# A change to a kernel

A Trainium2 kernel in raw Bass. Each change is traced through the code before it is run; then its result is given, and at the end why.

## The inputs

From the reference program:

~~~python
kernel_name = 'mk_sandwich_d2_jaxref_r8_1e046e'
~~~

The reference program's inputs, by name, type and shape:

~~~text
L0_attn_x: float32 [2, 512, 256]
L0_attn_wq: float32 [256, 256]
L0_attn_wk: float32 [64, 256]
L0_attn_wv: float32 [64, 256]
L0_attn_wo: float32 [256, 256]
L0_ffn_W1: float32 [1024, 256]
L0_ffn_W2: float32 [256, 1024]
L0_ffn_W3: float32 [1024, 256]
L1_attn_Wk: float32 [256, 256]
L1_attn_bk: float32 [256]
L1_attn_Wv: float32 [256, 256]
L1_attn_bv: float32 [256]
L1_attn_Wr: float32 [256, 256]
L1_attn_br: float32 [256]
L1_attn_Wo: float32 [256, 256]
L1_attn_bo: float32 [256]
L1_attn_tmk: float32 [256]
L1_attn_tmv: float32 [256]
L1_attn_tmr: float32 [256]
L1_attn_u: float32 [256]
L1_attn_w: float32 [256]
L1_ffn_gate_w: float32 [256, 32]
L1_ffn_wg: float32 [32, 256, 96]
L1_ffn_wu: float32 [32, 256, 96]
L1_ffn_wd: float32 [32, 96, 256]
L1_ffn_sg: float32 [256, 704]
L1_ffn_su: float32 [256, 704]
L1_ffn_sd: float32 [704, 256]
L1_ffn_seg: float32 [256, 1]
~~~

## The kernel

This version passes the check below. Parts that the changes do not touch are left out, as marked.

~~~python
from contextlib import ExitStack, contextmanager
import numpy as np
import concourse.bass as bass
from concourse import mybir
F32 = mybir.dt.float32
F32R = mybir.dt.float32r
BF16 = mybir.dt.bfloat16
U32 = mybir.dt.uint32
ALU = mybir.AluOpType
ACT = mybir.ActivationFunctionType
AX = mybir.AxisListType
P = 128
D = 256
DC = D // P
B, T = 2, 512
N = B * T
TILES = N // P
TPB = T // P
NKV, GQ, HD = 8, 4, 8
NG = B * NKV
HID = 1024
HC = HID // P
E, TOPK, F, SF = 32, 4, 96, 704
MC = -(-(E * F + SF) // P)
PLACES = 4
RW = 34
TMR, TMK, TMV, UK, WD, BK, BV, BR = range(8)
MIXES = (TMK, TMV, TMR)
LN_EPS = 1e-5
QUANT_EPS = 1e-5
MASKED = -1e30
class Chain:
    def __init__(self, eng, sem):
        self.eng, self.sem, self.n, self.off = eng, sem, 0, 0
    def step(self, ins):
        ins.then_inc(self.sem, 1)
        self.n += 1
        return ins
    def settle(self):
        self.eng.wait_ge(self.sem, self.off + self.n)
    @contextmanager
    def loop(self, count, per):
        before = self.n
        with self.eng.Fori(0, count) as i:
            self.off = i * per
            yield i
            assert self.n - before == per, (self.n - before, per)
        self.off, self.n = 0, before + count * per
def need(eng, sem, value):
    if not isinstance(value, int) or value > 0:
        eng.wait_ge(sem, value)
def sandwich_kernel(nc, x, consts, wq, wk, wv, wo, w1, w3, w2, mix_w, vecs, bo, route_w, moe_w,
                    select, out):
    ctx = ExitStack()
    with ctx:
        def sem(name):
            return ctx.enter_context(nc.semaphore(name))
        at = [(nc.sbuf_base + 31) // 32 * 32]
        SIZE = {F32: 4, F32R: 4, BF16: 2, U32: 4}
        def sb(name, shape, dt):
            size = int(np.prod(shape[1:])) * SIZE[dt]
            t = nc.alloc_sbuf_tensor_at(name, shape, dt, offset=at[0])
            at[0] += (size + 31) // 32 * 32
            assert at[0] <= nc.sbuf_usable_end, (name, at[0])
            return t
        xa = sb("xa", [P, TILES, D], F32)
        xb = sb("xb", [P, TILES, D], F32)
        ident = sb("ident", [P, P], F32)
# ... lines 69 to 97 left out
        def place(start, *wanted):
            at[0] = start
            made = [sb(*w) for w in wanted]
            return made, at[0]
# ... lines 102 to 105 left out
        (probs, v_now, o_cols), end = place(
            stage, ("probs", [P, 2, 10, T], F32), ("v_now", [P, 2, TPB, 32], F32),
            ("o_cols", [P, 2, T], F32))
# ... lines 109 to 113 left out
        (xn0, cols0_hi, cols0_lo, w2b, wraw, qf), end = place(
            stage, ("xn0", [P, TPB, D], F32), ("cols0_hi", [P, DC, N], F32R),
            ("cols0_lo", [P, DC, N], F32R), ("w2b", [P, HC, D], F32),
            ("wraw", [P, 4, DC * D], F32), ("qf", [P, DC, T], F32))
# ... lines 118 to 126 left out
        (w1raw, w3raw), _ = place(half_q - 2 * DC * HID * 4, ("w1raw", [P, DC, HID], F32),
                                  ("w3raw", [P, DC, HID], F32))
        (cols_hi, cols_lo, rows, rwhi, rwlo, sg, hf, select_sb), end = place(
            half_q, ("cols_hi", [P, DC, N], F32R), ("cols_lo", [P, DC, N], F32R),
            ("rows", [P, TILES, D], F32), ("rwhi", [P, 4, DC, D], F32R),
            ("rwlo", [P, 4, DC, D], F32R), ("sg", [P, 2, T], F32), ("hf", [P, 2, T], F32),
            ("select_sb", [P, MC * P], BF16))
        assert end <= stage
        (rwraw,), _ = place(half_q + 4 * DC * N * 4, ("rwraw", [P, 4, DC, D], F32))
        (h_hi, h_lo), end = place(stage, ("h_hi", [P, 2, T], F32R), ("h_lo", [P, 2, T], F32R))
        mixing = end
        (xT, mix, mixed, m_hi, m_lo, ct, iota), end = place(
            mixing, ("xT", [P, DC, T + 8], F32), ("mix", [P, DC, T], F32),
            ("mixed", [P, 2, DC, T], F32), ("m_hi", [P, 3, DC, T], F32R),
            ("m_lo", [P, 3, DC, T], F32R), ("ct", [P, N], BF16),
            ("iota", [P, E], F32))
        (gate_hi, gate_lo, bo_sb), end = place(
            end, ("gate_hi", [P, DC, RW], F32R), ("gate_lo", [P, DC, RW], F32R),
            ("bo_sb", [P, D], F32))
        (logits, top8, topi, topf, wtop, wsum, comb, eq, cb), end = place(
            end, ("logits", [P, TILES, RW], F32), ("top8", [P, TILES, 8], F32),
            ("topi", [P, TILES, 8], U32), ("topf", [P, TILES, 8], F32),
            ("wtop", [P, TILES, TOPK + 1], F32), ("wsum", [P, TILES, 2], F32),
            ("comb", [P, TPB, E + 1], F32), ("eq", [P, TPB, E], F32), ("cb", [P, TPB, P], BF16))
        (gate_raw,), end = place(end, ("gate_raw", [P, DC, RW], F32))
        (decay, gain), _ = place(mixing, ("decay", [P, DC, T], F32), ("gain", [P, DC, T], F32))
        (num, den), _ = place(mixing + DC * (T + 8 + T) * 4, ("num", [P, DC, T], F32),
                              ("den", [P, DC, T], F32))
        (mraw,), _ = place(wsg_at, ("mraw", [P, PLACES, 3 * D], F32))
        (mslot_hi, mslot_lo), end = place(region, ("mslot_hi", [P, PLACES, 3 * D], F32R),
                                          ("mslot_lo", [P, PLACES, 3 * D], F32R))
        assert end <= half_q
        ps = ctx.enter_context(nc.psum_tensor("ps", [P, 8, 512], F32))
        q_dram = nc.dram_tensor("q_parts_scratch", (3, D, N), BF16).ap()
        k_dram = nc.dram_tensor("k_parts_scratch", (3, 3 * NKV * HD, N), BF16).ap()
# ... lines 162 to 245 left out
        proj_r = sem("receptance_projection_done")
        k_read = sem("key_projection_read")
        decay_done = sem("decay_ready")
        gain_done = sem("gain_ready")
        v_read = sem("value_projection_read")
        wkv_done = sem("wkv_ready")
        wkv_hi = sem("wkv_hi_ready")
        wkv_lo = sem("wkv_lo_ready")
        z_biased = sem("z_biased")
        route_mm = sem("routing_logits_done")
        route_ex = sem("routing_exponent_ready")
        route_exp = sem("routing_exp_done")
        route_rows = sem("routing_rows_ready")
        route_t = sem("routing_transposed")
        route_cols = sem("routing_cols_ready")
        m_loaded = [sem(f"expert_chunk_loaded_{i}") for i in range(PLACES)]
        m_hi_ready = sem("expert_hi_ready")
        m_lo_ready = sem("expert_lo_ready")
        bc_full = sem("routing_broadcast_done")
        t_done = sem("hidden_product_done")
        s_out = sem("out_stored")
        UNITS = ([(3, h, 1) for h in range(4)] + [(2, h, 1) for h in range(4)]
                 + [(1, 0, 2), (1, 2, 2), (0, 0, 2), (0, 2, 2)])
        PIECES = ([[(0, h, 0)] for h in range(4)] + [[(1, h, 0), (3, h, 384)] for h in range(4)]
                  + [[(2, 0, 0), (2, 1, 256)], [(2, 2, 0), (2, 3, 256)]])
        WHERE = {(t, h): (u, c) for u, pieces in enumerate(PIECES) for t, h, c in pieces}
        SLOTS = NG + 4
        MT_AT, MROW_AT, OT_AT, DIV_AT, PV_AT, OC_AT = 3, 5, 1, 3, 7, 9
        FIRST, PAIRS = 4, 4
        def slots(eng, body, per=None):
            for n in range(FIRST):
                body(n, n % 2, n // 2)
            with (eng.Fori(0, PAIRS) if per is None else eng.loop(PAIRS, per)) as i:
                body(i * 2 + FIRST, 0, i + FIRST // 2)
                body(i * 2 + (FIRST + 1), 1, i + FIRST // 2)
            for n in range(FIRST + 2 * PAIRS, SLOTS):
                body(n, n % 2, n // 2)
        def has(n, lag):
            return not isinstance(n, int) or 0 <= n - lag < NG
        def col_bank(turn, b, k):
            return k if b == 0 and turn < 2 else 4 + 2 * b + k
        TURNS = {(0, 0): 0, (1, 0): 1, (0, 1): 2, (1, 1): 3, (3, 0): 4, (3, 1): 5}
        ALL_TURNS = {(0, 0): 0, (1, 0): 1, (0, 1): 2, (1, 1): 3, (2, 0): 4, (3, 0): 5,
                     (2, 1): 6, (3, 1): 7}
        NORMS = [(0, 0), (0, 1), (1, 0), (2, 0), (1, 1), (2, 1), (3, 0), (3, 1)]
        SCAN_AT, OUT_AT, COL_AT, ROUTE_AT = 3, 13, 16, 17
        SCAN_STEPS = [(0, 0), (1, 0), (0, 1), (0, 2), (0, 3), (1, 1), (1, 2), (1, 3)]
        def z_bank(part, b):
            return 2 if part == 0 and b == 0 else 4 + 2 * b
        def z_tile(part, b, t):
            return ps[:, z_bank(part, b) + t // 2, (t % 2) * D:(t % 2 + 1) * D]
        block = ctx.enter_context(nc.Block())
        @block.sync
        def _(sp):
            for b in range(B):
                sp.dma_start(xa[:, b * TPB:(b + 1) * TPB, :],
                             x_rows[:, b * TPB:(b + 1) * TPB, :]).then_inc(s_x[b], 16)
                if b == 0:
                    sp.dma_start(ident[:], consts[:, 0:P]).then_inc(s_const, 16)
            for n, w in enumerate((wq, wk, wv, wo)):
                cols = w.shape[1]
                sp.dma_start(wraw[:, n, 0:DC * cols],
# ... lines 308 to 311 left out
            def spill(b):
                sp.wait_ge(k_split, b + 1)
                for i in range(3):
                    rows_i = slice(i * NKV * HD, (i + 1) * NKV * HD)
                    sp.dma_start(
                        k_dram[:, rows_i, b * T:(b + 1) * T].rearrange("j r t -> r j t"),
                        kparts[b][:, :, :]).then_inc(k_spilled, 16)
                sp.wait_ge(q_split, DC * (b + 1))
                for i in range(3):
                    sp.dma_start(
                        q_dram[i, :, b * T:(b + 1) * T].rearrange("(m p) t -> p m t", p=P),
                        qparts[b][:, i, :, :]).then_inc(q_spilled, 16)
            def load_k(b):
                sp.wait_ge(k_spilled, 48 * (b + 1))
                if b == 0:
                    sp.wait_ge(s_ready, 3)
                for j in range(3):
                    sp.dma_start(
                        k_all[24 * j:24 * j + 24, b * NKV * T:(b + 1) * NKV * T]
                        .rearrange("r (k t) -> r k t", k=NKV),
                        k_dram[j, :, b * T:(b + 1) * T]
                        .rearrange("(r k) t -> r k t", k=NKV)).then_inc(k_in[b], 16)
            def load_q(g, par, turn):
                need(sp, q_in[par], turn * 48)
                for j in range(3):
                    sp.dma_start(
                        q_all[24 * j:24 * j + 24, bass.ds(g * (GQ * T), GQ * T)]
                        .rearrange("r (h t) -> r h t", h=GQ),
                        q_dram[:, :, bass.ds(g // NKV * T, T)]
                        .rearrange("i (d h) t -> (i d) h t", d=HD)
                        [:, bass.ds(g % NKV * GQ, GQ), :]).then_inc(q_in[par], 16)
# ... lines 343 to 382 left out
            def load_chunk(v, place):
                if not isinstance(v, int) or v >= PLACES:
                    sp.wait_ge(m_lo_ready, v - (PLACES - 1))
                elif v == 2:
                    sp.wait_ge(down_done, B * HC)
                sp.dma_start(mraw[:, place, :],
                             moe_w[bass.ds(v % MC, 1)].rearrange("o p f -> p (o f)"))\
                    .then_inc(m_loaded[place], 16)
# ... lines 391 to 401 left out
        def _(pool):
# ... lines 403 to 411 left out
            def power(n):
                b = n if n < 2 else NORMS[n // 2 - 1][1] if n < 14 else n - 14
                h = slice(b * TPB, (b + 1) * TPB)
                pool.wait_ge(ln_var, n + 1)
                pool.tensor_tensor(rstd[:, h], ve[:, h], halfneg[:, h], ALU.pow)\
                    .then_inc(ln_rstd, 1)
# ... lines 418 to 443 left out
            def await_units(g, k, count):
                need(pool, st_exp, g * 10 + count)
                chain.step(pool.tensor_tensor(waited[:, k:k + 1], zero[:, :, 0], zero[:, :, 0],
                                              ALU.add))
            def hide(par, first, last, column, width):
                tiles = probs[:, par, first:last, :].rearrange("p u (b c) -> p (u b) c", c=width)
                tiles = tiles[:, :, column:column + P]
                pool.affine_select(
                    out=tiles, in_=tiles, compare_op=ALU.is_ge, fill=0.0, base=0,
                    pattern=[[0, GQ], [1, P]], channel_multiplier=-1).then_inc(hidden, 1)
# ... lines 454 to 497 left out
            pool.wait_ge(pv_done, NG)
            pool.tensor_copy(rwhi[:, :, :, :], rwraw[:, :, :, :]).then_inc(rw_hi, 1)
            pool.wait_ge(rw_hi, 1)
            pool.tensor_tensor(rwlo[:, :, :, :], rwraw[:, :, :, :], rwhi[:, :, :, :].bitcast(F32),
# ... lines 502 to 508 left out
            def mix_low(b, q):
                for k in range(DC):
                    pool.wait_ge(mix_hi, (3 * b + q) * DC + k + 1)
                    pool.tensor_tensor(m_lo[:, q, k, :], mixed[:, (3 * b + q) % 2, k, :],
                                       m_hi[:, q, k, :].bitcast(F32), ALU.subtract)\
                        .then_inc(mix_lo, 1)
            def chunk_low(v, place):
                pool.wait_ge(m_hi_ready, v + 1)
                pool.tensor_tensor(mslot_lo[:, place, :], mraw[:, place, :],
                                   mslot_hi[:, place, :].bitcast(F32), ALU.subtract)\
                    .then_inc(m_lo_ready, 1)
# ... lines 520 to 547 left out
        def _(dve):
            chain = Chain(dve, s_dve)
            def rows_of_batch(b):
                h = slice(b * TPB, (b + 1) * TPB)
                dve.wait_ge(ln_rstd, b + 1)
                chain.step(dve.scalar_tensor_tensor(nmr[:, h], mv[:, h, 0], -1.0, rstd[:, h],
                                                    ALU.mult, ALU.mult))
                chain.settle()
                if b >= 1:
                    dve.wait_ge(tr_done, 2 * b)
                for t in range(TPB):
                    u = b * TPB + t
                    dve.tensor_scalar(xn0[:, t, :], xa[:, u, :], rstd[:, u:u + 1], nmr[:, u:u + 1],
                                      ALU.mult, ALU.add).then_inc(ln_rows, 1)
            def cols_low(b):
                cs = slice(b * T, (b + 1) * T)
                for k in range(DC):
                    dve.wait_ge(hi_done, 2 * b + k + 1)
                    dve.tensor_tensor(cols0_lo[:, k, cs], ps[:, 2 * b + k, :],
                                      cols0_hi[:, k, cs].bitcast(F32), ALU.subtract)\
                        .then_inc(lo_done, 1)
# ... lines 569 to 581 left out
            for n in range(4):
                cols = DC * (64 if n in (1, 2) else D)
                dve.tensor_reduce(asum[:, n:n + 1], wraw[:, n, 0:cols], AX.X, ALU.add,
                                  apply_absolute_value=True).then_inc(s_abs, 1)
            cols_low(0)
            rows_of_batch(1)
# ... lines 588 to 607 left out
            def split_three(dst, src, done):
                chain.step(dve.tensor_copy(dst(0), src))
                chain.settle()
                chain.step(dve.tensor_tensor(src, src, dst(0), ALU.subtract))
                chain.settle()
                chain.step(dve.tensor_copy(dst(1), src))
                chain.settle()
                dve.tensor_tensor(dst(2), src, dst(1), ALU.subtract).then_inc(done, 1)
# ... lines 616 to 621 left out
            def statistics(b, source):
                for t in range(TPB):
                    chain.step(dve.bn_stats(st6[:, b * TPB + t, :], source(t)))
                chain.settle()
                for t in range(TPB):
                    chain.step(dve.bn_aggr(mv[:, b * TPB + t, :], st6[:, b * TPB + t, :]))
                chain.settle()
            def out_stats(part, b):
                h = slice(b * TPB, (b + 1) * TPB)
                if part % 2 == 0:
                    dve.wait_ge(z_done, part + b + 1)
                elif part == 1:
                    dve.wait_ge(down_done, HC * (b + 1))
                else:
                    dve.wait_ge(down_done, HC * B + MC * (b + 1))
                if part == 2:
                    for pair in range(2):
                        dve.tensor_tensor(
                            rows[:, b * TPB + 2 * pair:b * TPB + 2 * pair + 2, :],
                            ps[:, z_bank(part, b) + pair, :].rearrange("p (t d) -> p t d", t=2),
                            bo_sb[:, :].unsqueeze(1).to_broadcast((P, 2, D)), ALU.add)\
                            .then_inc(z_biased, 1)
                    dve.wait_ge(z_biased, 2 * b + 2)
                    statistics(b, lambda t: rows[:, b * TPB + t, :])
                else:
                    statistics(b, lambda t: z_tile(part, b, t))
                if part == 0:
                    dve.tensor_scalar(ve[:, h], mv[:, h, 1], so2[:, 0:1], LN_EPS,
                                      ALU.mult, ALU.add).then_inc(ln_var, 1)
                else:
                    dve.tensor_scalar(ve[:, h], mv[:, h, 1], LN_EPS, None, ALU.add)\
                        .then_inc(ln_var, 1)
# ... lines 654 to 675 left out
            def in_apply(part, b):
                new = (xb, xa)[part % 2]
                h = slice(b * TPB, (b + 1) * TPB)
                dve.wait_ge(ln_rstd, 2 * NORMS.index((part, b)) + 4)
                chain.step(dve.scalar_tensor_tensor(nmr[:, h], mv[:, h, 0], -1.0, rstd[:, h],
                                                    ALU.mult, ALU.mult))
                chain.settle()
                for t in range(b * TPB, (b + 1) * TPB):
                    dve.tensor_scalar(rows[:, t, :], new[:, t, :], rstd[:, t:t + 1],
                                      nmr[:, t:t + 1], ALU.mult, ALU.add).then_inc(rows_ready, 1)
            def split_low(turn, b):
                for k in range(DC):
                    dve.wait_ge(cols_h, DC * TURNS[turn, b] + k + 1)
                    dve.tensor_tensor(cols_lo[:, k, b * T:(b + 1) * T],
                                      ps[:, col_bank(turn, b, k), :],
                                      cols_hi[:, k, b * T:(b + 1) * T].bitcast(F32),
                                      ALU.subtract).then_inc(cols_l, 1)
            def slot(n, par, pair):
                for u, (qt, h0, nh) in enumerate(UNITS):
                    if has(n, 0):
# ... lines 696 to 700 left out
                        dve.tensor_reduce(
                            negm[:, par, qt, h0:h0 + nh],
                            ps[:, u % 4, 0:nh * w].rearrange("p (h t) -> p h t", h=nh),
                            AX.X, ALU.max, negate=True).then_inc(s1_read, 1)
                    if u == 2 and has(n, 2):
                        g = n - 2
# ... lines 707 to 755 left out
            def mixes(b, q):
                for k in range(DC):
                    n = (3 * b + q) * DC + k
                    dve.wait_ge(mix_tmp, n + 1)
                    if n >= 2 * DC:
                        dve.wait_ge(mix_lo, n - 2 * DC + 1)
                    dve.scalar_tensor_tensor(
                        mixed[:, (3 * b + q) % 2, k, :], xT[:, k, 1:T + 1],
                        vec[:, MIXES[q], k:k + 1], mix[:, k, :], ALU.mult, ALU.add)\
                        .then_inc(mix_done, 1)
            def read_keys(b):
                dve.wait_ge(mix_done, 3 * (b + 1) * DC)
                for m in range(DC):
                    dve.wait_ge(proj_k, 2 * b + m + 1)
                    dve.tensor_scalar(decay[:, m, :], ps[:, 4 + 2 * b + m, :], ubk[:, m:m + 1],
                                      vec[:, WD, m:m + 1], ALU.add, ALU.max).then_inc(k_read, 1)
                    dve.tensor_scalar(gain[:, m, :], ps[:, 4 + 2 * b + m, :], ubw[:, m:m + 1],
                                      0.0, ALU.add, ALU.min).then_inc(k_read, 1)
            def scan(b, m, step):
                if step == 0:
                    dve.wait_ge(gain_done, 2 * b + m + 1)
                    dve.wait_ge(mix_lo, 3 * (b + 1) * DC)
                    dve.wait_ge(proj_v, 2 * b + m + 1)
                    dve.scalar_tensor_tensor(num[:, m, :], ps[:, 4 + 2 * b + m, :],
                                             vec[:, BV, m:m + 1], gain[:, m, :], ALU.add,
                                             ALU.mult).then_inc(v_read, 1)
                    chain.step(dve.tensor_tensor_scan(den[:, m, :], decay[:, m, :],
                                                      gain[:, m, :], 0.0, ALU.mult, ALU.add))
                    dve.wait_ge(v_read, 2 * b + m + 1)
                    chain.step(dve.tensor_tensor_scan(num[:, m, :], decay[:, m, :],
                                                      num[:, m, :], 0.0, ALU.mult, ALU.add))
                    chain.settle()
                elif step < 3:
                    part = slice((step - 1) * T // 2, step * T // 2)
                    chain.step(dve.reciprocal(gain[:, m, part], den[:, m, part]))
                else:
                    chain.settle()
                    chain.step(dve.tensor_tensor(num[:, m, :], num[:, m, :], gain[:, m, :],
                                                 ALU.mult))
                    chain.settle()
                    dve.wait_ge(proj_r, 2 * b + m + 1)
                    dve.scalar_tensor_tensor(den[:, m, :], ps[:, 4 + 2 * b + m, :],
                                             vec[:, BR, m:m + 1], num[:, m, :], ALU.add,
                                             ALU.mult).then_inc(wkv_done, 1)
                    dve.wait_ge(wkv_hi, 2 * b + m + 1)
                    dve.tensor_tensor(cols_lo[:, m, b * T:(b + 1) * T], den[:, m, :],
                                      cols_hi[:, m, b * T:(b + 1) * T].bitcast(F32),
                                      ALU.subtract).then_inc(wkv_lo, 1)
            def start_columns(b):
                if b >= 1:
                    dve.wait_ge(wkv_lo, DC * b)
                dve.memset(xT[:, :, 0:1], 0.0).then_inc(xt_zero, 1)
            dve.wait_ge(pv_done, NG)
            start_columns(0)
            for u in range(B * HC - 2):
# ... lines 811 to 828 left out
                if u == 13:
                    scan(0, 0, 0)
                    scan(0, 1, 0)
            for m, step in SCAN_STEPS[2:]:
                scan(0, m, step)
            start_columns(1)
# ... lines 835 to 839 left out
            out_stats(1, 1)
            split_low(3, 0)
            out_apply(1, 1)
            in_apply(1, 1)
            def route_top(b):
                h = slice(b * TPB, (b + 1) * TPB)
                dve.wait_ge(route_mm, b + 1)
                chain.step(dve.tensor_copy(
                    logits[:, h, :],
                    ps[:, 4 + 2 * b, 0:TPB * RW].rearrange("p (t c) -> p t c", c=RW)))
                chain.settle()
                for t in range(b * TPB, (b + 1) * TPB):
                    chain.step(dve.max(top8[:, t, :], logits[:, t, 0:E]))
                chain.settle()
                for t in range(b * TPB, (b + 1) * TPB):
                    chain.step(dve.max_index(topi[:, t, :], top8[:, t, :], logits[:, t, 0:E]))
                chain.step(dve.tensor_tensor(
                    wtop[:, h, 0:TOPK], top8[:, h, 0:TOPK],
                    top8[:, h, 0:1].to_broadcast((P, TPB, TOPK)), ALU.subtract))
# ... lines 859 to 862 left out
            def route_weights(b):
                h = slice(b * TPB, (b + 1) * TPB)
                dve.wait_ge(route_exp, b + 1)
                dve.wait_ge(route_ex, b + 1)
# ... lines 867 to 906 left out
            def keep_route(b):
                dve.wait_ge(route_t, b + 1)
                dve.tensor_copy(ct[:, b * T:(b + 1) * T],
                                ps[:, 5 + 2 * b, 0:T // 2].bitcast(BF16)).then_inc(route_cols, 1)
# ... lines 911 to 927 left out
                dve.wait_ge(down_done, u - 1)
                dve.tensor_tensor(h_lo[:, par, :], hf[:, par, :], h_hi[:, par, :].bitcast(F32),
                                  ALU.subtract).then_inc(h_lo_done, 1)
            for v in range(MC):
                expert_unit(v, v % 4, v % 2)
                if v < 2:
                    mixes(1, v + 1)
                if v == 1:
                    read_keys(1)
                if SCAN_AT <= v < SCAN_AT + 8:
                    scan(1, *SCAN_STEPS[v - SCAN_AT])
                if v == OUT_AT:
                    out_stats(2, 1)
                if v == OUT_AT + 1:
                    out_apply(2, 1)
                if v == OUT_AT + 2:
                    in_apply(2, 1)
                if v == COL_AT:
                    split_low(3, 1)
                if v == ROUTE_AT:
                    route_top(1)
                if v == ROUTE_AT + 1:
                    route_weights(1)
                if v == ROUTE_AT + 2:
                    route_split(1)
                if v == ROUTE_AT + 4:
                    keep_route(1)
            for v in range(MC, MC + 2):
# ... lines 956 to 964 left out
        def _(act):
# ... lines 966 to 970 left out
            for b in range(B):
                cs = slice(b * T, (b + 1) * T)
                for k in range(DC):
                    act.wait_ge(tr_done, 2 * b + k + 1)
                    act.copy(cols0_hi[:, k, cs], ps[:, 2 * b + k, :]).then_inc(hi_done, 1)
            act.wait_ge(s_scale, 1)
            for b in range(B):
                act.wait_ge(kv_mm, 2 * b + 1)
                if b >= 1:
                    act.wait_ge(k_split, b)
                act.copy(kf[:, :], ps[0:64, 2 * b, :]).then_inc(k_scaled, 1)
                for m in range(DC):
                    act.wait_ge(q_mm, 2 * b + m + 1)
# ... lines 984 to 994 left out
            act.wait_ge(butterfly, 1)
            act.copy(w2hi[:, :, :], w2b[:, :, :]).then_inc(butterfly, 1)
            def split_high(turn, b):
                for k in range(DC):
                    act.wait_ge(cols_full, DC * ALL_TURNS[turn, b] + k + 1)
                    act.copy(cols_hi[:, k, b * T:(b + 1) * T], ps[:, col_bank(turn, b, k), :])\
                        .then_inc(cols_h, 1)
            def shift(part, b):
                new = (xb, xa)[part % 2]
                if part < 3:
                    act.wait_ge(rows_ready, (NORMS.index((part, b)) + 1) * TPB)
                for t in range(b * TPB, (b + 1) * TPB):
                    if part == 3:
                        act.wait_ge(z_read, 3 * TILES + t + 1)
                    ins = act.activation(new[:, t, :], new[:, t, :], ACT.Identity,
                                         bias=nmrz[:, t:t + 1])
                ins.then_inc(x_new, 1)
            def slot(n, par, pair):
                for u in range(10):
# ... lines 1014 to 1020 left out
                    if u == OC_AT and has(n, 3):
# ... lines 1022 to 1025 left out
                        need(act, ot_full, g - 1)
                        act.copy(o_cols[:, par ^ 1, :], ps[:, 7, :]).then_inc(o_copied, 1)
                if isinstance(n, int) and n == 0:
                    act.wait_ge(w2_mm, HC // 2)
# ... lines 1030 to 1032 left out
                    act.wait_ge(w2_hi_done, 1)
                    act.copy(w2hi[:, :, :], w2a[:, :, :]).then_inc(w2_hi_done, 1)
                if isinstance(n, int) and n in (14, 15):
                    raw, hi = ((w1raw, w1hi), (w3raw, w3hi))[n - 14]
                    act.wait_ge(s_post[n - 14], 16 * DC)
                    act.copy(hi[:, :, :], raw[:, :, :]).then_inc(w13_hi, 1)
                if isinstance(n, int) and n == 16:
                    split_high(0, 0)
# ... lines 1041 to 1044 left out
            def silu(u, bank, par):
                act.wait_ge(up_g, u + 1)
                act.activation(sg[:, par, :], ps[:, bank, :], ACT.Silu).then_inc(silu_done, 1)
            def high(u, par):
                act.wait_ge(mul_done, u + 1)
                need(act, down_done, u - 1)
                act.copy(h_hi[:, par, :], hf[:, par, :]).then_inc(h_hi_done, 1)
            def columns(b):
                act.wait_ge(xt_zero, b + 1)
                for k in range(DC):
                    act.wait_ge(cols_full, DC * ALL_TURNS[2, b] + k + 1)
                    act.copy(xT[:, k, 1:T + 1], ps[:, col_bank(2, b, k), :]).then_inc(xt_ready, 1)
            def mixes(b, q):
                act.wait_ge(xt_ready, 2 * b + 2)
                at = (3 * b + q) % 2
                first = (3 * b + q) * DC
                for k in range(DC):
                    need(act, mix_done, first + k - 1)
                    act.mul(mix[:, k, :], xT[:, k, 0:T], omt[:, q, k:k + 1]).then_inc(mix_tmp, 1)
                if b >= 1:
                    act.wait_ge([proj_k, proj_v, proj_r][q], DC * b)
                for k in range(DC):
                    act.wait_ge(mix_done, first + k + 1)
                    if MIXES[q] == TMR:
                        act.activation(mixed[:, at, k, :], mixed[:, at, k, :], ACT.Silu)\
                            .then_inc(mix_silu, 1)
                        act.wait_ge(mix_silu, DC * b + k + 1)
                    act.copy(m_hi[:, q, k, :], mixed[:, at, k, :]).then_inc(mix_hi, 1)
            def exponents(b):
                for m in range(DC):
                    act.wait_ge(k_read, 4 * b + 2 * m + 2)
                    act.activation(decay[:, m, :], decay[:, m, :], ACT.Exp,
                                   bias=nwd[:, m:m + 1], scale=-1.0).then_inc(decay_done, 1)
                    act.activation(gain[:, m, :], gain[:, m, :], ACT.Exp).then_inc(gain_done, 1)
            def wkv_high(b, m):
                act.wait_ge(wkv_done, 2 * b + m + 1)
                act.copy(cols_hi[:, m, b * T:(b + 1) * T], den[:, m, :]).then_inc(wkv_hi, 1)
            def chunk_high(v, place, turn):
                act.wait_ge(m_loaded[place], turn * 16 + 16)
                need(act, down_done, v + (B * HC - PLACES + 1) if not isinstance(v, int)
                     else max(v - PLACES, -2) + 1 + B * HC)
                act.copy(mslot_hi[:, place, :], mraw[:, place, :]).then_inc(m_hi_ready, 1)
            for u in range(B * HC - 2):
                par = u % 2
# ... lines 1089 to 1104 left out
            for u in range(B * HC - 2, B * HC):
                act.wait_ge(mul_done, u - 1)
                silu(u, 2 * (u % 2), u % 2)
            wkv_high(0, 0)
            wkv_high(0, 1)
            for u in range(B * HC - 2, B * HC):
                high(u, u % 2)
            chunk_high(0, 0, 0)
            chunk_high(1, 1, 0)
            split_high(3, 0)
            columns(1)
            def route(b):
                h = slice(b * TPB, (b + 1) * TPB)
                act.wait_ge(route_ex, b + 1)
                act.activation(wtop[:, h, :], wtop[:, h, :], ACT.Exp).then_inc(route_exp, 1)
            route(0)
            mixes(1, 0)
            shift(2, 0)
            shift(1, 1)
            def expert(u, r, par):
                act.wait_ge(mul_done, u - 1)
                silu(u, (3 * r) % 4, par)
                high(u, par)
            for v in range(MC):
                expert(v + HC * B, v % 4, v % 2)
                chunk_high(v + 2, (v + 2) % PLACES, (v + 2) // PLACES)
                if v < 2:
                    mixes(1, v + 1)
                if v == 1:
                    exponents(1)
                if v in (SCAN_AT + 4, SCAN_AT + 7):
                    wkv_high(1, v == SCAN_AT + 7)
                if v == COL_AT:
                    split_high(3, 1)
                    shift(2, 1)
                if v == ROUTE_AT:
                    route(1)
            for v in range(MC, MC + 2):
                expert(v + HC * B, v % 4, v % 2)
                chunk_high(v + 2, (v + 2) % PLACES, (v + 2) // PLACES)
            shift(3, 0)
            with act.Fori(0, (MC - 2) // 4 - 1) as i:
                for r in range(4):
                    expert(i * 4 + (HC * B + MC + 2 + r), (MC + 2 + r) % 4, r % 2)
# ... lines 1149 to 1156 left out
        def _(pe):
            pe.wait_ge(s_ready, 1)
            pe.wait_ge(s_abs, 4)
            pe.matmul(ps[:, 7, 0:4], ones[:, :], asum[:, :], start=True, stop=True)\
                .then_inc(s_tot, 1)
            pe.wait_ge(s_const, 16)
            pe.wait_ge(s_constb, 32)
            for b in range(B):
                for k in range(DC):
                    for t in range(TPB):
                        pe.wait_ge(ln_rows, b * TPB + t + 1)
                        mm = pe.transpose(ps[:, 2 * b + k, t * P:(t + 1) * P],
                                          xn0[:, t, k * P:(k + 1) * P], ident[:, :])
                    mm.then_inc(tr_done, 1)
            pe.wait_ge(s_sign, 4)
# ... lines 1172 to 1195 left out
            def score_rows(g, u):
                qt, h0, nh = UNITS[u]
                need(pe, s1_read, g * 12 + u - 3)
                w = (qt + 1) * P
                for h in range(h0, h0 + nh):
                    c = (h - h0) * w
                    pe.matmul(ps[:, u % 4, c:c + w],
                              q_all[0:72, bass.ds(g * (GQ * T) + (h * T + qt * P), P)],
                              k_all[0:72, bass.ds(g * T, w)], start=True, stop=False)
                    mm = pe.matmul(ps[:, u % 4, c + w - P:c + w], identb[:, :], hide_cols[:, :],
                                   start=False, stop=True)
                mm.then_inc(s1_full, 1)
            def score_cols(g, u):
                need(pe, st_exp, g * 10 + u - 1)
                for kt, h, c in PIECES[u]:
                    w = T - kt * P
                    mm = pe.matmul(ps[:, 4 + u % 2, c:c + w],
                                   k_all[0:75, bass.ds(g * T + kt * P, P)],
                                   q_all[0:75, bass.ds(g * (GQ * T) + (h * T + kt * P), w)],
                                   start=True, stop=True)
                mm.then_inc(st_full, 1)
            def transposes(turn, b, tile):
                for k in range(DC):
                    for t in range(TPB):
                        mm = pe.transpose(ps[:, col_bank(turn, b, k), t * P:(t + 1) * P],
                                          tile(t, k), ident[:, :])
                    mm.then_inc(cols_full, 1)
            def rows_tile(b):
                return lambda t, k: rows[:, b * TPB + t, k * P:(k + 1) * P]
            att_v = att[:, :].rearrange("p (b k s c) -> p b k s c", b=B, k=DC, c=P)
            def att_tile(b):
                return lambda t, k: att_v[:, b, k, t, :]
            def out_product(b):
                pe.wait_ge(cols_l, DC * TURNS[0, b] + DC)
                for t in range(TPB):
                    ts = slice(b * T + t * P, b * T + (t + 1) * P)
                    for n, (k, c) in enumerate((k, c) for k in range(DC)
                                               for c in (cols_hi, cols_lo)):
                        mm = pe.matmul(z_tile(0, b, t), c[:, k, ts],
                                       wsg[:, 3, k * D:(k + 1) * D],
                                       start=(n == 0), stop=(n == 2 * DC - 1))
                mm.then_inc(z_done, 1)
            def three_passes(out, lhs_hi, lhs_lo, rhs_hi, rhs_lo, first, last):
                pe.matmul(out, lhs_hi, rhs_hi, start=first, stop=False)
                pe.matmul(out, lhs_lo, rhs_hi, start=False, stop=False)
                return pe.matmul(out, lhs_hi, rhs_lo, start=False, stop=last)
            def down(part, b, u, par, w_hi, w_lo, start):
                pe.wait_ge(h_lo_done, u + 1)
                for t in range(TPB):
                    ts = slice(t * P, (t + 1) * P)
                    pairs = ((h_hi, w_hi), (h_lo, w_hi), (h_hi, w_lo))
                    for n, (h, w) in enumerate(pairs):
                        mm = pe.matmul(z_tile(part, b, t), h[:, par, ts], w,
                                       start=start and n == 0 and t % 2 == 0, stop=False,
                                       skip_group_check=True)
                return mm
# ... lines 1252 to 1317 left out
            def mlp_up(u):
                b, j, bank = u // HC, u % HC, 2 * (u % 2)
                cs = slice(b * T, (b + 1) * T)
                js = slice(j * P, (j + 1) * P)
                for w, (hi, lo) in enumerate(((w1hi, w1lo), (w3hi, w3lo))):
                    need(pe, silu_done if w == 0 else mul_done, u - 1)
                    for k in range(DC):
                        mm = three_passes(ps[:, bank + w, :], hi[:, k, js], lo[:, k, js],
                                          cols_hi[:, k, cs], cols_lo[:, k, cs],
                                          k == 0, k == DC - 1)
                    mm.then_inc(up_u if w else up_g, 1)
            def mlp_down(u):
                b, j = u // HC, u % HC
                if j == 0:
                    pe.wait_ge(z_read, (b + 1) * TPB)
                mm = down(1, b, u, u % 2, w2hi[:, j, :], w2lo[:, j, :], j == 0)
                mm.then_inc(down_done, 1)
# ... lines 1335 to 1340 left out
            def project(b, q, w, bank, done):
                pe.wait_ge(mix_lo, (3 * b + q + 1) * DC)
                for m in range(DC):
                    ms = slice(m * P, (m + 1) * P)
                    for k in range(DC):
                        mm = three_passes(ps[:, bank + m, :], rwhi[:, w, k, ms],
                                          rwlo[:, w, k, ms], m_hi[:, q, k, :],
                                          m_lo[:, q, k, :], k == 0, k == DC - 1)
                    mm.then_inc(done, 1)
            def keys(b):
                pe.wait_ge(rw_lo, 1)
                pe.wait_ge(xt_ready, 2 * b + 2)
                project(b, 0, 0, 4 + 2 * b, proj_k)
            def values(b):
                pe.wait_ge(k_read, 4 * b + 4)
                project(b, 1, 1, 4 + 2 * b, proj_v)
            def receptances(b):
                pe.wait_ge(v_read, 2 * b + 2)
                project(b, 2, 2, 4 + 2 * b, proj_r)
            def mix_out(b):
                pe.wait_ge(wkv_lo, 2 * b + 2)
                for t in range(TPB):
                    ts = slice(b * T + t * P, b * T + (t + 1) * P)
                    for k in range(DC):
                        mm = three_passes(z_tile(2, b, t), cols_hi[:, k, ts], cols_lo[:, k, ts],
                                          rwhi[:, 3, k, :], rwlo[:, 3, k, :],
                                          k == 0, k == DC - 1)
                mm.then_inc(z_done, 1)
            def logits_of(b):
                pe.wait_ge(gate_split, 1)
                pe.wait_ge(cols_l, DC * TURNS[3, b] + DC)
                for t in range(TPB):
                    ts = slice(b * T + t * P, b * T + (t + 1) * P)
                    for k in range(DC):
                        mm = three_passes(ps[:, 4 + 2 * b, t * RW:(t + 1) * RW],
                                          cols_hi[:, k, ts], cols_lo[:, k, ts],
                                          gate_hi[:, k, :], gate_lo[:, k, :],
                                          k == 0, k == DC - 1)
                mm.then_inc(route_mm, 1)
            def route_columns(b):
                pe.wait_ge(route_rows, b + 1)
                for t in range(TPB):
                    mm = pe.transpose(
                        ps[:, 5 + 2 * b, 0:T // 2].bitcast(BF16)[:, t * P:(t + 1) * P],
                        cb[:, t, :], identb[:, :])
                mm.then_inc(route_t, 1)
            def expert_up(v, r, b, chunk):
                u = v + HC * B
                cs = slice(b * T, (b + 1) * T)
                pe.wait_ge(m_lo_ready, v + 1)
                for w in range(2):
                    if w == 0:
                        pe.wait_ge(mul_done, u - 1)
                    else:
                        pe.wait_ge(silu_done, u)
                    for k in range(DC):
                        c = w * D + k * P
                        mm = three_passes(ps[:, (3 * r + w) % 4, :],
                                          mslot_hi[:, r, c:c + P], mslot_lo[:, r, c:c + P],
                                          cols_hi[:, k, cs], cols_lo[:, k, cs],
                                          k == 0, k == DC - 1)
                    mm.then_inc(up_u if w else up_g, 1)
                need(pe, t_done, v)
                if isinstance(v, int) and v == 0:
# ... lines 1405 to 1408 left out
                pe.matmul(ps[:, (3 * r + 2) % 4, :], select_sb[:, bass.ds(chunk * P, P)],
                          ct[:, cs], start=True, stop=True).then_inc(bc_full, 1)
            def expert_down(v, r, b, start=False):
                par = r % 2
                down(3, b, v + HC * B, par, mslot_hi[:, r, 2 * D:3 * D],
                     mslot_lo[:, r, 2 * D:3 * D], start).then_inc(down_done, 1)
# ... lines 1415 to 1431 left out
                    keys(0)
                if u == 13:
                    values(0)
                if u == 14:
                    receptances(0)
            mlp_down(B * HC - 1)
            pe.wait_ge(rows_ready, 4 * TPB)
            transposes(3, 0, rows_tile(0))
            logits_of(0)
            pe.wait_ge(rows_ready, 5 * TPB)
            transposes(2, 1, rows_tile(1))
            pe.wait_ge(s_select, 16)
            expert_up(0, 0, 0, 0)
            for v in range(1, MC):
                expert_up(v, v % 4, 0, v)
                expert_down(v - 1, (v - 1) % 4, 0, start=v == 1)
                if v == 2:
                    values(1)
                if v == SCAN_AT + 2:
                    receptances(1)
                if v == SCAN_AT + 9:
                    mix_out(1)
                if v == COL_AT:
                    pe.wait_ge(rows_ready, 6 * TPB)
                    transposes(3, 1, rows_tile(1))
                if v == COL_AT + 1:
                    logits_of(1)
                if v == ROUTE_AT + 4:
                    route_columns(1)
            pe.wait_ge(cols_l, DC * TURNS[3, 1] + DC)
            for v in range(MC, MC + 2):
                expert_up(v, v % 4, 1, v - MC)
                expert_down(v - 1, (v - 1) % 4, 0 if v == MC else 1, start=v == MC + 1)
            with pe.Fori(0, (MC - 2) // 4) as i:
                for r in range(4):
                    q = (MC + 2 + r) % 4
                    expert_up(i * 4 + (MC + 2 + r), q, 1, i * 4 + (2 + r))
                    expert_down(i * 4 + (MC + 1 + r), (q + 3) % 4, 1)
            expert_down(2 * MC - 1, (2 * MC - 1) % 4, 1)
def kernel(**inputs):
# ... lines 1472 to 1476 left out
    def turned(w):
        return _np.ascontiguousarray(w.T)
    def by_part(w, heads):
        return _np.ascontiguousarray(
            w.reshape(D, heads, HD).transpose(0, 2, 1).reshape(D, heads * HD))
    def chunked(experts, shared):
        flat = _np.concatenate([
            experts.transpose(1, 0, 2).reshape(D, E * F), shared,
            _np.zeros((D, MC * P - E * F - SF), shared.dtype)], axis=1)
        return flat.reshape(DC, P, MC, P).transpose(2, 1, 0, 3).reshape(MC, P, D)
    place = _np.arange(P)
# ... lines 1488 to 1491 left out
    consts = _np.concatenate([
        _np.eye(P), hide, had, _np.tile(_np.arange(E), (P, 1))], axis=1)
# ... lines 1494 to 1521 left out
    for name, v in arrays.items():
        v = _np.ascontiguousarray(v)
        named[f"in_{name}"] = v
        aps.append(nc.dram_tensor(f"in_{name}", v.shape, _mybir.dt.from_np(v.dtype),
                                  kind="ExternalInput").ap())
    aps.append(nc.dram_tensor("out_x", (N, D), _mybir.dt.float32, kind="ExternalOutput").ap())
# ... lines 1528 to 1531 left out
~~~

## The check

Each version is built for the chip and then run in the instruction-level simulator with its race detector on. The run must end, and the outputs must be finite and agree with the reference within bounds. A version can fail by a data race, a semaphore race, a deadlock, NaN or inf, wrong values, a read of memory that it has not written, or a refusal by the build. The simulator fills memory that was never written with NaN and refuses most reads of bytes that still belong to an earlier tile.

## Change 1, to the kernel above

~~~diff
--- before.py
+++ after.py
@@ -148,7 +148,8 @@
             ("topi", [P, TILES, 8], U32), ("topf", [P, TILES, 8], F32),
             ("wtop", [P, TILES, TOPK + 1], F32), ("wsum", [P, TILES, 2], F32),
             ("comb", [P, TPB, E + 1], F32), ("eq", [P, TPB, E], F32), ("cb", [P, TPB, P], BF16))
-        (gate_raw,), end = place(end, ("gate_raw", [P, DC, RW], F32))
+        (gate_raw, logits_t), end = place(end, ("gate_raw", [P, DC, RW], F32),
+                                          ("logits_t", [RW, T], F32))
         (decay, gain), _ = place(mixing, ("decay", [P, DC, T], F32), ("gain", [P, DC, T], F32))
         (num, den), _ = place(mixing + DC * (T + 8 + T) * 4, ("num", [P, DC, T], F32),
                               ("den", [P, DC, T], F32))
@@ -252,7 +253,9 @@
         wkv_hi = sem("wkv_hi_ready")
         wkv_lo = sem("wkv_lo_ready")
         z_biased = sem("z_biased")
-        route_mm = sem("routing_logits_done")
+        logit_cols = sem("routing_logits_as_columns")
+        logit_copied = sem("routing_logits_copied")
+        route_mm = sem("routing_logits_as_rows")
         route_ex = sem("routing_exponent_ready")
         route_exp = sem("routing_exp_done")
         route_rows = sem("routing_rows_ready")
@@ -288,8 +291,9 @@
         ALL_TURNS = {(0, 0): 0, (1, 0): 1, (0, 1): 2, (1, 1): 3, (2, 0): 4, (3, 0): 5,
                      (2, 1): 6, (3, 1): 7}
         NORMS = [(0, 0), (0, 1), (1, 0), (2, 0), (1, 1), (2, 1), (3, 0), (3, 1)]
-        SCAN_AT, OUT_AT, COL_AT, ROUTE_AT = 3, 13, 16, 17
-        SCAN_STEPS = [(0, 0), (1, 0), (0, 1), (0, 2), (0, 3), (1, 1), (1, 2), (1, 3)]
+        SCAN_AT, OUT_AT, COL_AT, ROUTE_AT = 3, 14, 17, 19
+        SCAN_STEPS = [(0, 0), (1, 0), (0, 1), (0, 2), (0, 3), (1, 1), (0, 4), (1, 2), (1, 3),
+                      (1, 4)]
         def z_bank(part, b):
             return 2 if part == 0 and b == 0 else 4 + 2 * b
         def z_tile(part, b, t):
@@ -785,10 +789,10 @@
                     chain.step(dve.tensor_tensor_scan(num[:, m, :], decay[:, m, :],
                                                       num[:, m, :], 0.0, ALU.mult, ALU.add))
                     chain.settle()
-                elif step < 3:
+                elif step <= 2:
                     part = slice((step - 1) * T // 2, step * T // 2)
                     chain.step(dve.reciprocal(gain[:, m, part], den[:, m, part]))
-                else:
+                elif step == 3:
                     chain.settle()
                     chain.step(dve.tensor_tensor(num[:, m, :], num[:, m, :], gain[:, m, :],
                                                  ALU.mult))
@@ -797,6 +801,7 @@
                     dve.scalar_tensor_tensor(den[:, m, :], ps[:, 4 + 2 * b + m, :],
                                              vec[:, BR, m:m + 1], num[:, m, :], ALU.add,
                                              ALU.mult).then_inc(wkv_done, 1)
+                else:
                     dve.wait_ge(wkv_hi, 2 * b + m + 1)
                     dve.tensor_tensor(cols_lo[:, m, b * T:(b + 1) * T], den[:, m, :],
                                       cols_hi[:, m, b * T:(b + 1) * T].bitcast(F32),
@@ -846,7 +851,7 @@
                 dve.wait_ge(route_mm, b + 1)
                 chain.step(dve.tensor_copy(
                     logits[:, h, :],
-                    ps[:, 4 + 2 * b, 0:TPB * RW].rearrange("p (t c) -> p t c", c=RW)))
+                    ps[:, 5 + 2 * b, 0:TPB * RW].rearrange("p (t c) -> p t c", c=RW)))
                 chain.settle()
                 for t in range(b * TPB, (b + 1) * TPB):
                     chain.step(dve.max(top8[:, t, :], logits[:, t, 0:E]))
@@ -934,7 +939,7 @@
                     mixes(1, v + 1)
                 if v == 1:
                     read_keys(1)
-                if SCAN_AT <= v < SCAN_AT + 8:
+                if SCAN_AT <= v < SCAN_AT + len(SCAN_STEPS):
                     scan(1, *SCAN_STEPS[v - SCAN_AT])
                 if v == OUT_AT:
                     out_stats(2, 1)
@@ -1070,6 +1075,11 @@
                             .then_inc(mix_silu, 1)
                         act.wait_ge(mix_silu, DC * b + k + 1)
                     act.copy(m_hi[:, q, k, :], mixed[:, at, k, :]).then_inc(mix_hi, 1)
+            def copy_logits(b):
+                act.wait_ge(logit_cols, b + 1)
+                if b >= 1:
+                    act.wait_ge(route_mm, b)
+                act.copy(logits_t[:, :], ps[0:RW, 4 + 2 * b, :]).then_inc(logit_copied, 1)
             def exponents(b):
                 for m in range(DC):
                     act.wait_ge(k_read, 4 * b + 2 * m + 2)
@@ -1112,6 +1122,7 @@
             chunk_high(0, 0, 0)
             chunk_high(1, 1, 0)
             split_high(3, 0)
+            copy_logits(0)
             columns(1)
             def route(b):
                 h = slice(b * TPB, (b + 1) * TPB)
@@ -1132,10 +1143,12 @@
                     mixes(1, v + 1)
                 if v == 1:
                     exponents(1)
-                if v in (SCAN_AT + 4, SCAN_AT + 7):
-                    wkv_high(1, v == SCAN_AT + 7)
+                if v in (SCAN_AT + 4, SCAN_AT + 8):
+                    wkv_high(1, v == SCAN_AT + 8)
                 if v == COL_AT:
                     split_high(3, 1)
+                if v == COL_AT + 1:
+                    copy_logits(1)
                     shift(2, 1)
                 if v == ROUTE_AT:
                     route(1)
@@ -1358,24 +1371,29 @@
                 pe.wait_ge(v_read, 2 * b + 2)
                 project(b, 2, 2, 4 + 2 * b, proj_r)
             def mix_out(b):
-                pe.wait_ge(wkv_lo, 2 * b + 2)
-                for t in range(TPB):
+                for k, t in [(0, 0), (0, 1), (0, 2), (0, 3), (1, 0), (1, 1), (1, 2), (1, 3)]:
+                    if k == 0 and t % 2 == 0:
+                        pe.wait_ge(wkv_lo, DC * b + t // 2 + 1)
                     ts = slice(b * T + t * P, b * T + (t + 1) * P)
-                    for k in range(DC):
-                        mm = three_passes(z_tile(2, b, t), cols_hi[:, k, ts], cols_lo[:, k, ts],
-                                          rwhi[:, 3, k, :], rwlo[:, 3, k, :],
-                                          k == 0, k == DC - 1)
+                    pairs = ((cols_hi, rwhi), (cols_lo, rwhi), (cols_hi, rwlo))
+                    for n, (c, w) in enumerate(pairs):
+                        mm = pe.matmul(z_tile(2, b, t), c[:, k, ts], w[:, 3, k, :],
+                                       start=k == 0 and n == 0 and t % 2 == 0,
+                                       stop=k == DC - 1 and n == 2, skip_group_check=True)
                 mm.then_inc(z_done, 1)
             def logits_of(b):
                 pe.wait_ge(gate_split, 1)
                 pe.wait_ge(cols_l, DC * TURNS[3, b] + DC)
+                cs = slice(b * T, (b + 1) * T)
+                for k in range(DC):
+                    mm = three_passes(ps[0:RW, 4 + 2 * b, :], gate_hi[:, k, :], gate_lo[:, k, :],
+                                      cols_hi[:, k, cs], cols_lo[:, k, cs], k == 0, k == DC - 1)
+                mm.then_inc(logit_cols, 1)
+            def logit_rows(b):
+                pe.wait_ge(logit_copied, b + 1)
                 for t in range(TPB):
-                    ts = slice(b * T + t * P, b * T + (t + 1) * P)
-                    for k in range(DC):
-                        mm = three_passes(ps[:, 4 + 2 * b, t * RW:(t + 1) * RW],
-                                          cols_hi[:, k, ts], cols_lo[:, k, ts],
-                                          gate_hi[:, k, :], gate_lo[:, k, :],
-                                          k == 0, k == DC - 1)
+                    mm = pe.transpose(ps[:, 5 + 2 * b, t * RW:(t + 1) * RW],
+                                      logits_t[:, t * P:(t + 1) * P], ident[0:RW, 0:RW])
                 mm.then_inc(route_mm, 1)
             def route_columns(b):
                 pe.wait_ge(route_rows, b + 1)
@@ -1438,6 +1456,7 @@
             pe.wait_ge(rows_ready, 4 * TPB)
             transposes(3, 0, rows_tile(0))
             logits_of(0)
+            logit_rows(0)
             pe.wait_ge(rows_ready, 5 * TPB)
             transposes(2, 1, rows_tile(1))
             pe.wait_ge(s_select, 16)
@@ -1449,13 +1468,15 @@
                     values(1)
                 if v == SCAN_AT + 2:
                     receptances(1)
-                if v == SCAN_AT + 9:
+                if v == SCAN_AT + 10:
                     mix_out(1)
                 if v == COL_AT:
                     pe.wait_ge(rows_ready, 6 * TPB)
                     transposes(3, 1, rows_tile(1))
                 if v == COL_AT + 1:
                     logits_of(1)
+                if v == COL_AT + 2:
+                    logit_rows(1)
                 if v == ROUTE_AT + 4:
                     route_columns(1)
             pe.wait_ge(cols_l, DC * TURNS[3, 1] + DC)
~~~

### Trace

1. The diff in order.
   - SBUF: `logits_t [34, 512]` F32 is placed after `gate_raw`.
   - Semaphores: `logit_cols` and `logit_copied` are new; `route_mm` now means logits as rows.
   - Constants: `OUT_AT, COL_AT, ROUTE_AT` go from 13, 16, 17 to 14, 17, 19; `SCAN_STEPS` has 10 entries.
   - DVE: `scan` step 3 is split, and the `cols_lo` write becomes step 4. `route_top` reads bank 5+2b instead of 4+2b. The scan window becomes `len(SCAN_STEPS)`.
   - ACT: `copy_logits` is added; the second `wkv_high(1, …)` moves to `SCAN_AT + 8`; `shift(2, 1)` moves one trip later.
   - PE: `mix_out` is reordered with new start flags; `logits_of` is turned to `ps[0:34, 4+2b, :]`; `logit_rows` is added; calls are moved.

2. Space and aliasing of `logits_t`. It adds 2048 bytes at the end of the `mixing` chain. From `mixing`, earlier tiles take 43200 + 1600 + 4160 + 288 = 49248 bytes, so `logits_t` lies at 49248 to 51296. `decay, gain` and `num, den` lie near the front, so neither touches it. `mslot` is asserted to end below `half_q`, and the `half_q` group below `stage`. The address of `stage` is in left-out lines, so the total cannot be formed; growth is 2 KiB. ACT's `act.copy(logits_t[:, :], …)` writes all 34 rows and 512 columns before PE reads them.

3. Scan steps, batch 0. DVE runs `SCAN_STEPS[2:]`: (0,1), (0,2), (0,3), (1,1), (0,4), (1,2), (1,3), (1,4). Could step 4 read `den[:, 0, :]` too early? Step 3 writes it with `wkv_done` += 1, ACT's `wkv_high(0, 0)` waits for 1 and raises `wkv_hi`, and step 4 waits `wkv_hi >= 1`. Between them, (1,1) reads `den[:, 1]` and writes `gain[:, 1]`, disjoint. Step (1,3) begins with `chain.settle()`, covering both reciprocals. All four step numbers of each m are present, so `wkv_lo` reaches 2.

4. Scan steps, batch 1. DVE at v=3..12 takes indices 0..9: (0,3) at v=7, (0,4) at v=9, (1,3) at v=11, (1,4) at v=12. ACT runs `wkv_high(1, 0)` at v=7 and `wkv_high(1, 1)` at v=11, matching. PE's `receptances(1)` is at v=5, before v=7. `mix_out(1)` is at v=13 and DVE's `out_stats(2, 1)` at v=14, waiting `z_done >= 4`. No circle appears: nothing that `mix_out(1)` waits for needs PE work after it.

5. Waits of `mix_out`. At (k,t) = (0,0) the wait is `wkv_lo >= 2b+1`; at (0,2) it is 2b+2. Tiles t=0,1 with k=0 need only `cols_hi/lo[:, 0]`, finished at 2b+1. All k=1 work follows the second wait. Which banks are overwritten? t=0,1 go to bank 4+2b, last read by step 3 for m=0, which precedes `wkv_lo` 2b+1. t=2,3 go to bank 5+2b, last read by step 3 for m=1, before 2b+2. So the reduced first wait still covers its bank. The call `mix_out(0)` is in left-out lines.

6. Accumulation flags of `mix_out`. Bank 4+2b: (0,0) n=0 has start and clears the whole bank; t=1 begins with start False on columns 256..511, whose bits are clear, so it overwrites; k=1 accumulates on both halves. The Trainium skill's page on PSUM names this idiom: `first_mm` only on the first matmul in a bank, with later groups in disjoint columns. Does the stop at (k=1, t=0) damage t=1's sum? The same page states that `last_mm` acts like 0x0. The interleaving carries `skip_group_check=True`, as does `down`. The second start, at t=2, is in the other bank. Sums are right.

7. Turned logits. `gate_hi[:, k, :]` is stationary with K=128, M=34; `cols_hi[:, k, cs]` moves N=512, exactly one bank. The output `ps[0:34, bank, :]` gets start only at k=0 first pass. The products hi·hi, lo·hi and hi·lo are the same three as before with roles swapped. Before writing, PE waits `cols_l >= 2*TURNS+2` (10 for b=0, 12 for b=1), so both col banks have been read by DVE, and by ACT before it through `cols_h`.

8. `copy_logits` and `logit_rows`. ACT waits `logit_cols >= b+1`, and for b=1 also `route_mm >= 1`, so PE's transposes of batch 0 have finished reading `logits_t`. PE then waits `logit_copied >= b+1`. Each transpose takes [34, 128] with `ident[0:34, 0:34]` to [128, 34] at columns 34t, up to 136, all F32. Its K, identity and output shapes agree. `ident` was awaited at PE's start. ACT may read PSUM and write SBUF.

9. Bank 5+2b now has two tenants. `route_top` copies columns 0..135 after `route_mm`, then settles. `route_columns` writes the bank only after `route_rows >= b+1`, which derives from those logits, although `route_split` is partly left out. For b=0, `expert_down(0)` starts in bank 4; PE has already waited `logit_copied >= 1`, so ACT's read of bank 4 is over. Bank 5 needs the `ct` copy before that start; the v==0 lines in `expert_up` are left out and unaltered. `transposes(2, 1)` goes to banks 6 and 7.

10. Could ACT's new copy block progress? Batch 0: ACT runs `split_high(3, 0)`, `copy_logits(0)`, then `columns(1)`. PE runs `transposes(3, 0)`, `logits_of(0)`, `logit_rows(0)`, `transposes(2, 1)`. The orders correspond. DVE's `split_low(3, 0)` stands before `out_apply(1, 1)`, and supplies `cols_l`. `columns(1)` already lay behind `logits_of(0)` on PE, so no new circle forms.

11. Batch 1 order. v=17: PE transposes, ACT `split_high`, DVE `split_low`, after `in_apply` at v=16. v=18: PE `logits_of(1)`, ACT `copy_logits(1)` then `shift(2, 1)`. v=19: PE `logit_rows(1)`, DVE `route_top(1)`, ACT `route(1)`. v=23: PE `route_columns(1)`, DVE `keep_route(1)`. MC is 30, so `ct` is ready before the batch 1 experts. The later shift still precedes `shift(3, 0)` and keeps the `x_new` count order. The trip placement of Pool's matching work is left out.

12. Weighing. The riskiest new access is `mix_out`'s early write into bank 4+2b with one start per bank; `wkv_lo >= DC*b + 1` and the column-disjoint flags close it. The second is reuse of `logits_t`, closed by `act.wait_ge(route_mm, b)`. What remains open is 2 KiB of space and left-out Pool lines. The forecast is a pass.

Verdict before the run: it passes the check (chance of passing: 85 in 100).

### Result

The version passed the check.

## Why change 1 passed

A near version failed with a data race:

~~~text
PsumBankConflict: PSUM bank conflict (core 0): DVE READ(ps) and the earlier PE WRITE(ps) both use PSUM bank 5, partitions 0-31, and nothing orders them: the earlier instruction is PE instruction #1713 and engine DVE is only synchronized with PE instructions through #1695.
Prior Instruction I-5803 :  PE Matmult out=[dt.float32@ps_set+2816:[[4096, 128], [1, 256]]] in=[dt.float32r@rwlo_112_set+1536:[[2048, 128], [1, 256]], dt.float32r@cols_hi_108_set+384:[[2048, 128], [1, 128]]] start_tensor_calc=False stop_tensor_calc=False tile_size=(128, 128) tile_position=(0, 0) 
[cut]
~~~

From that version to this one:

~~~diff
--- before.py
+++ after.py
@@ -1372,13 +1372,13 @@
                 project(b, 2, 2, 4 + 2 * b, proj_r)
             def mix_out(b):
-                for k in range(DC):
-                    pe.wait_ge(wkv_lo, DC * b + k + 1)
-                    for t in range(TPB):
-                        ts = slice(b * T + t * P, b * T + (t + 1) * P)
-                        pairs = ((cols_hi, rwhi), (cols_lo, rwhi), (cols_hi, rwlo))
-                        for n, (c, w) in enumerate(pairs):
-                            mm = pe.matmul(z_tile(2, b, t), c[:, k, ts], w[:, 3, k, :],
-                                           start=k == 0 and n == 0 and t % 2 == 0,
-                                           stop=k == DC - 1 and n == 2, skip_group_check=True)
+                for k, t in [(0, 0), (0, 1), (0, 2), (0, 3), (1, 0), (1, 1), (1, 2), (1, 3)]:
+                    if k == 0 and t % 2 == 0:
+                        pe.wait_ge(wkv_lo, DC * b + t // 2 + 1)
+                    ts = slice(b * T + t * P, b * T + (t + 1) * P)
+                    pairs = ((cols_hi, rwhi), (cols_lo, rwhi), (cols_hi, rwlo))
+                    for n, (c, w) in enumerate(pairs):
+                        mm = pe.matmul(z_tile(2, b, t), c[:, k, ts], w[:, 3, k, :],
+                                       start=k == 0 and n == 0 and t % 2 == 0,
+                                       stop=k == DC - 1 and n == 2, skip_group_check=True)
                 mm.then_inc(z_done, 1)
             def logits_of(b):
~~~

The easiest place to break was the new order of `mix_out`, which starts writing PSUM while the scan may still be reading it. `z_tile(2, b, t)` puts t=0,1 in bank 4+2b and t=2,3 in bank 5+2b. Step 3 of `scan` reads those banks as `ps[:, 4 + 2 * b + m, :]`.

The near version looped over k outside and waited only `wkv_lo >= DC * b + k + 1`, so all four t at k=0 ran after the first increment. The message names bank 5. The PE output at `ps_set+2816` is 5*512+256, with `cols_hi` offset 384 and `rwlo` offset 1536, so b=0, k=0, t=3, pass `cols_hi` with `rwlo`. The DVE read is likely step 3 for m=1; the message, as cut here, does not print that instruction.

This version waits at k=0 for t=0 and t=2, with `pe.wait_ge(wkv_lo, DC * b + t // 2 + 1)`. The second `wkv_lo` increment comes from step 4 for m=1, which waits `wkv_hi`. ACT raises that only after `wkv_done`, which step 3 raises when it has read bank 5+2b.

The rule, from the message and the Trainium skill's PSUM page: two engines on one bank and quadrant must be ordered. The unchanged kernel waited for `2 * b + 2` before any write.

On a chip. No chip run of this version is shown, and a pass in the simulator leaves that open.

The trace in hindsight. Step 5 decided it: it took the two banks separately and matched each to the `wkv_lo` value that ends its last DVE read, which is the line the near version lacked. Step 6 closed the start flags. No step that bears on the result is false; step 1's "one trip later" for `shift(2, 1)` holds only relative to `COL_AT`, since the call goes from v=16 to v=18, as step 11 has it.

Step 2's space total, step 5's call of `mix_out(0)`, step 9's route lines and step 11's Pool work rested on left-out lines. The build settles the space, since `sb` asserts that `at[0]` stays within `nc.sbuf_usable_end`; the pass settles the others for the simulator only.

To carry over. When a reordered matmul loop begins on a partial wait, check for each PSUM bank it writes, not only for each operand it reads, that the awaited count covers the last read of that bank by another engine.
